# A change to a kernel

A Trainium2 kernel in raw Bass. Each change is traced through the code before it is run; then its result is given, and at the end why.

## The inputs

From the reference program:

~~~python
kernel_name = 'mk_conv_seq_d2_conv_nchw512_r2_3fd8e4'
~~~

The reference program's inputs, by name, type and shape:

~~~text
x: float32 [2, 256, 48, 48]
L0_conv_Wq: float32 [256, 256]
L0_conv_bq: float32 [256]
L0_conv_Wk: float32 [256, 256]
L0_conv_bk: float32 [256]
L0_conv_Wv: float32 [256, 256]
L0_conv_bv: float32 [256]
L0_conv_Wo: float32 [256, 256]
L0_conv_bo: float32 [256]
L0_conv_W1: float32 [1024, 256]
L0_conv_b1: float32 [1024]
L0_conv_g1: float32 [1024]
L0_conv_be1: float32 [1024]
L0_conv_W2: float32 [256, 1024]
L0_conv_b2: float32 [256]
L0_conv_g2: float32 [256]
L0_conv_be2: float32 [256]
L1_conv_g: float32 [1, 256, 1, 1]
L1_conv_w_qkv: float32 [768, 256]
L1_conv_w_out: float32 [256, 256]
L1_conv_b_out: float32 [256]
~~~

## The kernel

This version passes the check below. Parts that the changes do not touch are left out, as marked.

~~~python
from contextlib import ExitStack
import numpy as np
import concourse.bass as bass
from concourse import mybir
F32 = mybir.dt.float32
F32R = mybir.dt.float32r
I32 = mybir.dt.int32
ALU = mybir.AluOpType
ACT = mybir.ActivationFunctionType
AX = mybir.AxisListType
P = 128
B, C, N = 2, 256, 48 * 48
KC = C // P
HEADS, D = 8, 32
MLP = 1024
MT = MLP // P
TOPK = 64
BN_EPS = 1e-5
SCALE = float(D) ** -0.5
BANK = 512
PAIR = 2 * P
PAIRS = N // PAIR
MCH = N // P
ALL_PAIRS = B * HEADS * PAIRS
CHUNK = 36
CHUNKS = N // CHUNK
# ... lines 27 to 32 stand in the diff
TGROUPS = [(m, min(4, MCH - m)) for m in range(0, MCH, 4)]
NTG = len(TGROUPS)
def cols(start, n):
    return slice(start, start + n) if isinstance(start, int) else bass.ds(start, n)
class Tally:
    semaphore = None
def wait_alone(engine, semaphore, value):
    engine.wait_ge(semaphore, value)
    engine.sem_inc(Tally.semaphore, 1)
def constants(nc, ctx):
    sb = lambda name, shape, dt=F32: ctx.enter_context(nc.sbuf_tensor(name, shape, dt))
    k = {
        "ident": sb("ident", [P, P]),
        "ones": sb("ones", [P, P]),
# ... lines 47 to 50 left out
    with nc.Block() as block:
# ... lines 52 to 59 left out
        def _(dve):
            dve.memset(k["ones"][:, :], 1.0)
            dve.wait_ge(made, 2)
            for quadrant in range(4):
                rows = slice(D * quadrant, D * quadrant + D)
                dve.tensor_copy(k["add_up"][rows, :], k["ident"][rows, rows])
    return k
X_PIECES = [(0, 0, BANK), (0, BANK, N), (1, 0, N)]
def load_x(sync, xs, x, piece, loaded):
    b, first, end = X_PIECES[piece]
    for kc in range(KC):
        sync.dma_start(xs[:, kc, b, first:end], x[b, kc * P:kc * P + P, first:end]).then_inc(loaded[piece], 16)
def first_needed(c):
    return [n for n, (b, first, end) in enumerate(X_PIECES) if c * BANK <= b * N + first < c * BANK + BANK]
AHEAD_Q = 3
class Operands:
    def __init__(self, nc, ctx, layer):
        sb = lambda name, shape: ctx.enter_context(nc.sbuf_tensor(layer + name, shape, F32R))
        sem = lambda name: ctx.enter_context(nc.semaphore(layer + name))
        self.k_stack = [sb(f"k_stack{n}", [P, N]) for n in range(2)]
        self.q_ring = [sb(f"q_ring{n}", [P, PAIR]) for n in range(AHEAD_Q)]
        self.k_loaded = [sem(f"k_loaded{b}") for b in range(B)]
        self.q_loaded = [sem(f"q_loaded{n}") for n in range(AHEAD_Q)]
HEAD_TILES = B * MCH
# ... lines 84 to 94 left out
    for pair in range(AHEAD_Q):
        load_query_parts(sync, operands.q_ring, q_parts, 0, pair, operands.q_loaded)
def project_heads(nc, xs, w, w_loaded, operands, q_parts, k_parts, v_all, x=None, weights=None, biases=None):
    CW = BANK
    NCH = B * N // CW
    ctx = ExitStack()
    with ctx:
        layer = "p0_" if biases else "p1_"
        sb = lambda name, shape, dt=F32: ctx.enter_context(nc.sbuf_tensor(layer + name, shape, dt))
        sem = lambda name: ctx.enter_context(nc.semaphore(layer + name))
# ... lines 105 to 111 left out
        if biases:
            bias, bias_v = sb("bias", [P, 2, KC]), sb("bias_v", [P, C])
# ... lines 114 to 121 left out
        def _(sync):
            if biases:
# ... lines 124 to 128 left out
                sync.dma_start(bias[:, 0, :], b_k).then_inc(bias_loaded, 16)
                sync.dma_start(bias[:, 1, :], b_q).then_inc(bias_loaded, 16)
# ... lines 131 to 169 left out
        def _(act):
            if biases:
                act.wait_ge(bias_loaded, 48)
            for n, (c, t, oc) in enumerate(pieces):
# ... lines 174 to 176 left out
                if biases:
                    act.activation(high[n % SLOTS][:, :], ps[n % SLOTS][:, :], ACT.Identity,
                                   bias=bias[:, t, oc:oc + 1]).then_inc(high_ready, 1)
                else:
                    act.activation(high[n % SLOTS][:, :], ps[n % SLOTS][:, :], ACT.Copy).then_inc(high_ready, 1)
        @block.vector
        def _(dve):
            if biases:
                dve.wait_ge(bias_loaded, 48)
            for n, (c, t, oc) in enumerate(pieces):
                dve.wait_ge(high_ready, n + 1)
                high_n = high[n % SLOTS][:, :].bitcast(F32)
                if biases:
                    dve.scalar_tensor_tensor(rest[n % SLOTS][:, :], ps[n % SLOTS][:, :], bias[:, t, oc:oc + 1], high_n,
                                             ALU.add, ALU.subtract).then_inc(rest_ready, 1)
# ... lines 192 to 195 left out
                if biases:
                    dve.tensor_tensor(v_all[:, n, :], ps_v[n % 2][:, :], bias_v[:, :], ALU.add).then_inc(v_kept, 1)
                else:
                    dve.tensor_copy(v_all[:, n, :], ps_v[n % 2][:, :]).then_inc(v_kept, 1)
def attention_top(nc, cst, operands, q_parts, k_parts, v_all, o_all):
    ctx = ExitStack()
    with ctx:
        sb = lambda name, shape, dt=F32: ctx.enter_context(nc.sbuf_tensor("a_" + name, shape, dt))
        sem = lambda name: ctx.enter_context(nc.semaphore("a_" + name))
        k_stack, q_ring, k_loaded, q_loaded = (operands.k_stack, operands.q_ring, operands.k_loaded,
                                               operands.q_loaded)
        v_s = [sb(f"v{n}", [P, MCH, D]) for n in range(2)]
        scores_all = sb("scores", [P, 4, N])
# ... lines 209 to 222 stand in the diff
        ps_s = ctx.enter_context(nc.psum_tensor("a_ps_s", [P, 5 * BANK], F32))
        ps_t = [ctx.enter_context(nc.psum_tensor(f"a_ps_t{n}", [P, BANK], F32)) for n in range(2)]
        ps_o = ctx.enter_context(nc.psum_tensor("a_ps_o", [P, BANK], F32))
        O_COL, FLAG_COL = PAIR, PAIR + 2 * D
        v_ready = sem("v_ready")
# ... lines 228 to 234 stand in the diff
        weighed, parts_ready, added, o_kept = sem("weighed"), sem("parts_ready"), sem("added"), sem("o_kept")
        inverse_ready = sem("inverse_ready")
        HEAD_PAIRS = B * PAIRS
        block = ctx.enter_context(nc.Block())
        @block.sync
        def _(sync):
            load_key_parts(sync, k_stack, k_parts, 0, 1, k_loaded[1])
            def per_head(h, h_next):
                for pair in range(HEAD_PAIRS):
                    sync.wait_ge(scores_done, h * HEAD_TILES + 2 * pair + 2)
                    then = pair + AHEAD_Q
                    load_query_parts(sync, q_ring, q_parts, h if then < HEAD_PAIRS else h_next,
                                     then % HEAD_PAIRS, q_loaded)
                    if pair % PAIRS == PAIRS - 1:
                        b = pair // PAIRS
                        load_key_parts(sync, k_stack, k_parts, h_next, b, k_loaded[b])
            with sync.Fori(0, HEADS - 1) as h:
                per_head(h, h + 1)
            per_head(HEADS - 1, HEADS - 1)
            for n in range(AHEAD_Q):
                sync.wait_ge(q_loaded[n], 32 * (HEADS * HEAD_PAIRS // AHEAD_Q + 1))
            for b in range(B):
                sync.wait_ge(k_loaded[b], 64 * (HEADS + 1))
        @block.tensor
        def _(pe):
            pe.sem_inc(parts_ready, 1)
            pe.sem_inc(o_kept, 1)
            def score(s, h, tile, first=False):
                ahead, s = divmod(s, HEAD_TILES)
                b, pair = s // MCH, s // 2
                if s % 2 == 0:
                    pe.wait_ge(q_loaded[pair % AHEAD_Q],
                               (h + ahead) * (32 * HEAD_PAIRS // AHEAD_Q) + 32 * (pair // AHEAD_Q + 1))
                if s % MCH == 0:
                    pe.wait_ge(k_loaded[b], (h + ahead) * 64 + 64)
                if not first:
                    pe.wait_ge(scores_kept, tile)
                for c, n in SCOLS:
# ... lines 273 to 279 stand in the diff
                                        probs[s % 2][:, P * (m0 + m):P * (m0 + m) + P], cst["ident"][:, :])
                last.then_inc(turned, 1)
            def weigh(s, g, tile):
                pe.wait_ge(turned_kept, tile * NTG + g + 1)
                m0, n = TGROUPS[g]
                for m in range(m0, m0 + n):
                    rows = slice(D * (m % 4), D * (m % 4) + D)
                    last = pe.matmul(ps_o[rows, P * (s % 2):P * (s % 2) + P], v_s[s // MCH][:, m, :], probs_t[:, m, :],
# ... lines 288 to 299 stand in the diff
                for u in range(2):
                    last = pe.matmul(ps_o[:, O_COL + D * u:O_COL + D * u + D], parts[:, P * u:P * u + P],
                                     cst["add_up"][:, :], start=True, stop=True)
                last.then_inc(added, 1)
# ... lines 304 to 330 stand in the diff
                act.wait_ge(scores_done, tile + 1)
                act.activation(scores_all[:, s % 4, :], ps_s[:, 0:N], ACT.Copy).then_inc(scores_kept, 1)
            def exponentials(s, tile, parity):
                act.wait_ge(masked_ready, tile + 1)
                act.activation(probs[s % 2][:, :], probs[s % 2][:, :], ACT.Exp, scale=SCALE,
                               bias=minus_max[parity][:, s % 2:s % 2 + 1], accum_out=sums[:, s % 2:s % 2 + 1]
                               ).then_inc(probs_ready, 1)
            def keep_turned(s, g, tile):
                m0, n = TGROUPS[g]
                act.wait_ge(turned, tile * NTG + g + 1)
                act.activation(probs_t[:, m0:m0 + n, :],
                               ps_t[(NTG * s + g) % 2][:, 0:n * P].rearrange("p (m q) -> p m q", q=P),
                               ACT.Copy).then_inc(turned_kept, 1)
            def penalty(u, parity):
# ... lines 345 to 353 stand in the diff
                for u in range(2):
                    last = act.activation(o_all[:, s + u, cols(h * D, D)], ps_o[:, O_COL + D * u:O_COL + D * u + D],
                                          ACT.Identity, scale=one_by_sum[parity][:, u:u + 1])
# ... lines 357 to 362 stand in the diff
                penalty(u, 0)
# ... lines 364 to 383 stand in the diff
            pool.sem_inc(weighed, MCH + 1)
            with pool.Fori(0, HEADS) as h:
                for p in range(HEAD_PAIRS):
                    tile = h * HEAD_TILES + 2 * p
                    if p % PAIRS == 0:
                        b = p // PAIRS
                        wait_alone(pool, weighed, h * HEAD_TILES + b * MCH + 1)
                        pool.tensor_copy(v_s[b][:, :, :],
                                         v_all[:, b * MCH:b * MCH + MCH, cols(h * D, D)]).then_inc(v_ready, 1)
                    for u in range(2):
                        pool.wait_ge(penalty_ready, tile + u + 1)
                        pool.tensor_tensor(probs[u][:, :], scores_all[:, 2 * (p % 2) + u, :], probs[u][:, :],
                                           ALU.subtract).then_inc(masked_ready, 1)
        @block.vector
        def _(dve):
            at = {"n": 0}
            def counted(instruction):
                at["n"] += 1
                instruction.then_inc(dve_order, 1)
                return at["n"]
            after = lambda n: dve.wait_ge(dve_order, n)
# ... lines 405 to 510 stand in the diff
def project_out(nc, cst, xs, o_all, x, w_o, b_o, mlp_weights, next_sources):
    CW = BANK
    NCH = B * N // CW
    ctx = ExitStack()
    with ctx:
        sb = lambda name, shape, dt=F32: ctx.enter_context(nc.sbuf_tensor("r_" + name, shape, dt))
        sem = lambda name: ctx.enter_context(nc.semaphore("r_" + name))
        w, bias = sb("w", [P, KC, C]), sb("bias", [P, KC])
        a = [sb(f"a{n}", [P, KC, CW]) for n in range(2)]
        ps_t = [ctx.enter_context(nc.psum_tensor(f"r_ps_t{n}", [P, CW], F32)) for n in range(4)]
        ps = [ctx.enter_context(nc.psum_tensor(f"r_ps{n}", [P, CW], F32)) for n in range(4)]
        w_loaded, x_loaded = sem("w_loaded"), [sem(f"x_loaded{n}") for n in range(len(X_PIECES))]
# ... lines 523 to 526 left out
        def _(sync):
            sync.dma_start(w[:, :, :], w_o.rearrange("(k p) o -> p k o", p=P)).then_inc(w_loaded, 16)
            sync.dma_start(bias[:, :], b_o).then_inc(w_loaded, 16)
# ... lines 530 to 533 left out
        def _(pe):
            def turn(c):
                for kc in range(KC):
                    n = KC * c + kc
                    if n >= 4:
                        pe.wait_ge(a_ready, n - 3)
                    for m in range(4):
                        last = pe.transpose(ps_t[n % 4][:, P * m:P * m + P],
                                            o_all[:, 4 * c + m, P * kc:P * kc + P], cst["ident"][:, :])
                    last.then_inc(turned, 1)
            turn(0)
            pe.wait_ge(w_loaded, 32)
            for c in range(NCH):
                if c + 1 < NCH:
                    turn(c + 1)
# ... lines 549 to 558 left out
        def _(act):
            for c in range(NCH):
                if c >= 2:
                    act.wait_ge(proj_done, KC * (c - 1))
                for kc in range(KC):
                    n = KC * c + kc
                    act.wait_ge(turned, n + 1)
                    act.activation(a[c % 2][:, kc, :], ps_t[n % 4][:, :], ACT.Copy).then_inc(a_ready, 1)
        @block.vector
        def _(dve):
            dve.wait_ge(w_loaded, 32)
            for c in range(NCH):
                for piece in first_needed(c):
                    dve.wait_ge(x_loaded[piece], 16 * KC)
                for oc in range(KC):
# ... lines 574 to 576 left out
                    dve.scalar_tensor_tensor(x_c, ps[n % 4][:, :], bias[:, oc:oc + 1], x_c,
                                             ALU.add, ALU.add).then_inc(added, 1)
class MlpWeights:
    def __init__(self, nc, ctx):
        sb = lambda name, shape: ctx.enter_context(nc.sbuf_tensor("m_" + name, shape, F32))
        sem = lambda name: ctx.enter_context(nc.semaphore("m_" + name))
# ... lines 583 to 597 left out
def mlp(nc, cst, xs, x1, weights, w_2, next_sources):
    CW = BANK
    NCH = B * N // CW
    ctx = ExitStack()
    with ctx:
        sb = lambda name, shape, dt=F32: ctx.enter_context(nc.sbuf_tensor("m_" + name, shape, dt))
        sem = lambda name: ctx.enter_context(nc.semaphore("m_" + name))
# ... lines 605 to 608 left out
        norm, g_scaled = sb("norm", [P, B * MCH]), sb("g_scaled", [P, KC])
# ... lines 610 to 613 left out
        ps_o = ctx.enter_context(nc.psum_tensor("m_ps_o", [P, KC, BANK], F32))
# ... lines 615 to 639 left out
        def _(pe):
            def hidden(c):
                for mt in range(MT):
                    pe.wait_ge(hid_kept, c * MT + mt + 1)
                    for kc in range(KC):
                        last = pe.matmul(ps_h[mt % 4][:, :], w1_s[:, kc, P * mt:P * mt + P],
                                         xf[:, kc, cols(c * CW, CW)], start=kc == 0, stop=kc == KC - 1)
                    last.then_inc(hid_done, 1)
            pe.wait_ge(w1_loaded, 16)
            with pe.Fori(0, NCH) as c:
                hidden(c)
            pe.wait_ge(w2_loaded, 16)
            with pe.Fori(0, NCH) as c:
                for oc in range(KC):
                    pe.wait_ge(y_kept, c * KC + oc + 1)
                    for mt in range(MT):
                        if oc == 0:
                            pe.wait_ge(relu_done, c * MT + mt + 1)
                        last = pe.matmul(ps_o[:, oc, :], w2_s[:, mt, P * oc:P * oc + P], hid[:, c, mt, :],
# ... lines 659 to 675 left out
        def _(act):
            act.sem_inc(hid_kept, 4)
            act.sem_inc(y_kept, KC)
            act.wait_ge(vec_loaded, 16 * 7)
            with act.Fori(0, NCH) as c:
                for mt in range(MT):
                    act.wait_ge(hid_done, c * MT + mt + 1)
                    act.activation(hid[:, c, mt, :], ps_h[mt % 4][:, :], ACT.Identity,
                                   bias=vec["b_1"][:, mt:mt + 1]).then_inc(hid_kept, 1)
# ... lines 685 to 687 left out
            def relu(c):
                for mt in range(MT):
                    act.activation(hid[:, c, mt, :], hid[:, c, mt, :], ACT.Relu, scale=scale1[:, mt:mt + 1],
                                   bias=shift1[:, mt:mt + 1]).then_inc(relu_done, 1)
            def keep_y(c):
                for oc in range(KC):
                    act.wait_ge(y_done, c * KC + KC)
                    act.activation(hid[:, c, oc, :], ps_o[:, oc, :], ACT.Identity,
                                   bias=vec["b_2"][:, oc:oc + 1]).then_inc(y_kept, 1)
# ... lines 697 to 704 left out
            for c in range(NCH + 1):
                if c < NCH:
                    for kc in range(KC):
                        last = act.activation(hid[:, c, kc, :], hid[:, c, kc, :], ACT.Identity,
                                              scale=scale2[:, kc:kc + 1], bias=shift2[:, kc:kc + 1])
# ... lines 710 to 715 left out
            act.activation(norm[:, :], ps_o[:, 0, 0:B * MCH], ACT.Sqrt).then_inc(norm_ready, 1)
# ... lines 717 to 726 left out
        def _(dve):
# ... lines 728 to 732 left out
            def batchnorm(blocks, stats, mean, gamma, beta, scale, shift, var_ready, dev_ready, ready, order):
# ... lines 734 to 737 left out
                dve.tensor_scalar(mean[:, :, 1], mean[:, :, 1], BN_EPS, None, ALU.add).then_inc(var_ready, 1)
                dve.wait_ge(dev_ready, 1)
                dve.reciprocal(scale[:, :], mean[:, :, 1]).then_inc(bn_order, 1)
                dve.wait_ge(bn_order, order + 2)
                dve.tensor_tensor(scale[:, :], scale[:, :], gamma[:, :], ALU.mult).then_inc(bn_order, 1)
                dve.wait_ge(bn_order, order + 3)
                dve.tensor_tensor(shift[:, :], mean[:, :, 0], scale[:, :], ALU.mult).then_inc(bn_order, 1)
# ... lines 745 to 753 left out
            with dve.Fori(0, NCH) as c:
                for oc in range(KC):
                    dve.wait_ge(y_kept, c * KC + oc + 1 + KC)
                    dve.bn_stats(stats2[:, oc, cols(c * 6, 6)], hid[:, c, oc, :]).then_inc(stats_ready, 1)
# ... lines 758 to 761 left out
            for c in range(NCH):
                dve.wait_ge(y_scaled, c + 1)
                dve.tensor_tensor(hid[:, c, 0:KC, :], hid[:, c, 0:KC, :], xf[:, :, c * CW:c * CW + CW],
                                  ALU.add).then_inc(x1_ready, 1)
# ... lines 766 to 776 left out
def attention_full(nc, cst, operands, q_parts, k_parts, v_all, o_all):
    ctx = ExitStack()
    with ctx:
        sb = lambda name, shape, dt=F32: ctx.enter_context(nc.sbuf_tensor("b_" + name, shape, dt))
        sem = lambda name: ctx.enter_context(nc.semaphore("b_" + name))
# ... lines 782 to 786 left out
        minus_max = [sb(f"minus_max{n}", [P, 1]) for n in range(3)]
# ... lines 788 to 792 left out
        ps_o = ctx.enter_context(nc.psum_tensor("b_ps_o", [P, BANK], F32))
        v_ready = sem("v_ready")
        scores_done, shifted_ready, soft_ready = sem("scores_done"), sem("shifted_ready"), sem("soft_ready")
        turned, kept_by_dve, kept_by_act = sem("turned"), sem("kept_by_dve"), sem("kept_by_act")
        weighed, parts_ready, added, o_ready = sem("weighed"), sem("parts_ready"), sem("added"), sem("o_ready")
        inverse_ready = sem("inverse_ready")
        BY_DVE, BY_ACT = 2, NTG - 2
        HEAD_PAIRS = B * PAIRS
        block = ctx.enter_context(nc.Block())
        @block.sync
        def _(sync):
            load_key_parts(sync, k_stack, k_parts, 0, 1, k_loaded[1])
            def per_head(h, h_next):
                for pair in range(HEAD_PAIRS):
                    sync.wait_ge(scores_done, h * HEAD_TILES + 2 * pair + 2)
# ... lines 808 to 816 left out
            for n in range(AHEAD_Q):
                sync.wait_ge(q_loaded[n], 32 * (HEADS * HEAD_PAIRS // AHEAD_Q + 1))
            for b in range(B):
                sync.wait_ge(k_loaded[b], 64 * (HEADS + 1))
        @block.gpsimd
        def _(pool):
            pool.sem_inc(weighed, PAIRS + 1)
            with pool.Fori(0, HEADS) as h:
                for b in range(B):
                    wait_alone(pool, weighed, h * HEAD_PAIRS + b * PAIRS + 1)
                    pool.tensor_copy(v_s[b][:, :, :],
                                     v_all[:, b * MCH:b * MCH + MCH, cols(h * D, D)]).then_inc(v_ready, 1)
        @block.tensor
        def _(pe):
            pe.sem_inc(kept_by_act, BY_ACT)
            pe.sem_inc(o_ready, 1)
            pe.sem_inc(parts_ready, 1)
            def score(s, h, tile, first=False):
                ahead, s = divmod(s, HEAD_TILES)
                b, pair = s // MCH, s // 2
                if s % 2 == 0:
                    pe.wait_ge(q_loaded[pair % AHEAD_Q],
                               (h + ahead) * (32 * HEAD_PAIRS // AHEAD_Q) + 32 * (pair // AHEAD_Q + 1))
                if s % MCH == 0:
                    pe.wait_ge(k_loaded[b], (h + ahead) * 64 + 64)
                if not first:
                    pe.wait_ge(shifted_ready, tile)
                for c, n in SCOLS:
                    last = pe.matmul(ps_s[:, c:c + n], q_ring[pair % AHEAD_Q][:, P * (s % 2):P * (s % 2) + P],
                                     k_stack[b][:, c:c + n], start=True, stop=True)
                last.then_inc(scores_done, 1)
            def turn(s, g, tile):
                if g < BY_DVE:
                    pe.wait_ge(kept_by_act, tile * BY_ACT + g + BY_ACT - 1)
                elif g < 2 * BY_DVE:
                    pe.wait_ge(kept_by_dve, tile * BY_DVE + g - 1)
                else:
                    pe.wait_ge(kept_by_act, tile * BY_ACT + g - 2 * BY_DVE + 1 + BY_ACT)
                m0, n = TGROUPS[g]
                for m in range(n):
                    last = pe.transpose(ps_t[(NTG * s + g) % 2][:, P * m:P * m + P],
                                        soft[s % 3][:, P * (m0 + m):P * (m0 + m) + P], cst["ident"][:, :])
                last.then_inc(turned, 1)
            def weigh(p, g, pair, h):
                if g == 0:
                    pe.wait_ge(parts_ready, pair + 1)
                    pe.wait_ge(o_ready, pair + 1)
                    if p % PAIRS == 0:
                        pe.wait_ge(v_ready, h * B + p // PAIRS + 1)
                if g < BY_DVE:
                    pe.wait_ge(kept_by_dve, pair * (2 * BY_DVE) + BY_DVE + g + 1)
                else:
                    pe.wait_ge(kept_by_act, pair * (2 * BY_ACT) + BY_ACT + g - BY_DVE + 1 + BY_ACT)
                m0, n = TGROUPS[g]
                for m in range(m0, m0 + n):
                    rows = slice(D * (m % 4), D * (m % 4) + D)
                    last = pe.matmul(ps_o[rows, 0:PAIR], v_s[p // PAIRS][:, m, :], soft_t[p % 2][:, m, :],
                                     start=m < 4, stop=m + 4 >= MCH)
                if g == NTG - 1:
                    last.then_inc(weighed, 1)
# ... lines 877 to 905 left out
        def _(act):
            def exponentials(s, tile):
                act.wait_ge(shifted_ready, tile + 1)
                act.activation(soft[s % 3][:, :], soft[s % 3][:, :], ACT.Exp, scale=-1.0,
                               bias=minus_max[s % 3][:, 0:1], accum_out=sums[s % 2][:, 0:1]).then_inc(soft_ready, 1)
# ... lines 911 to 928 left out
        def _(dve):
            def shift(s, tile):
                dve.wait_ge(scores_done, tile + 1)
                dve.tensor_scalar(soft[s % 3][:, :], ps_s[:, 0:N], -SCALE, None, ALU.mult, ALU.min,
                                  accum_out=minus_max[s % 3][:, 0:1]).then_inc(shifted_ready, 1)
# ... lines 934 to 959 left out
def output(nc, cst, o_all, x1, w_out, b_out, out):
# ... lines 961 to 963 left out
    with ctx:
        sb = lambda name, shape, dt=F32: ctx.enter_context(nc.sbuf_tensor("o_" + name, shape, dt))
        sem = lambda name: ctx.enter_context(nc.semaphore("o_" + name))
        w, bias = sb("w", [P, KC, C]), sb("bias", [P, KC])
# ... lines 968 to 992 left out
        def _(pe):
            pe.wait_ge(w_loaded, 32)
            def turn(c):
                for kc in range(KC):
                    n = KC * c + kc
                    if n >= 4:
                        pe.wait_ge(a_ready, n - 3)
                    for m in range(4):
                        last = pe.transpose(ps_t[n % 4][:, P * m:P * m + P],
                                            o_all[:, 4 * c + m, P * kc:P * kc + P], cst["ident"][:, :])
                    last.then_inc(turned, 1)
# ... lines 1004 to 1036 left out
def build(nc, t, out):
# ... lines 1038 to 1041 left out
    with ctx:
        cst = constants(nc, ctx)
# ... lines 1044 to 1065 left out
def per_partition(v, rows=P):
# ... lines 1067 to 1094 left out
~~~

## The check

Each version is built for the chip and then run in the instruction-level simulator with its race detector on. The run must end, and the outputs must be finite and agree with the reference within bounds. A version can fail by a data race, a semaphore race, a deadlock, NaN or inf, wrong values, a read of memory that it has not written, or a refusal by the build. The simulator fills memory that was never written with NaN and refuses most reads of bytes that still belong to an earlier tile. The race detector takes semaphore waits and drains, with what follows from them, as order. Queue order serves between TensorE's matmuls and transposes, except in the row-tile case below; on another engine it does not order a compute instruction's write after an earlier compute instruction's read, whatever the distance. It also counts as data races, when nothing orders them, two engines on one PSUM bank and 32-partition quadrant, reads included; two matmuls from different row tiles of one tiling mode into one bank and quadrant; and two Pool instructions in which different Q7 cores both read or both write the same 16 partitions, the cores being counted from each operand's start partition. A wait on an engine's compute instruction covers its earlier compute instructions. Most reads of SBUF or PSUM bytes last written under another tensor's name are refused, padding included.

## Change 1, to the kernel above

~~~diff
--- before.py
+++ after.py
@@ -27,6 +27,9 @@
 KEEP = 3
 REST = 8
 ROUNDS = TOPK // 8
+WINDOW = 24
+FIRST_GUESS = 0.5326
+AIM, STEP = 52, 0.0026
 LOWEST = -3.0e38
 STEEP = 2.0 ** 60
 SCOLS = [(c, min(BANK, N - c)) for c in range(0, N, BANK)]
@@ -209,14 +212,22 @@
         probs = [sb(f"probs{n}", [P, N]) for n in range(2)]
         probs_t = sb("probs_t", [P, MCH, P])
         scratch = sb("scratch", [P, N])
-        top8 = sb("top8", [P, 2, CHUNKS + REST, 8])
-        best, eight = sb("best", [P, 2, TOPK]), sb("eight", [P, 8])
-        missed, beyond = sb("missed", [P, 2, 2]), sb("beyond", [P, 2])
+        top8 = [sb(f"top8{n}", [P, 2, CHUNKS + REST, 8]) for n in range(2)]
+        below = sb("below", [P, 2, (CHUNKS + REST) * KEEP])
+        best, eight = sb("best", [P, 2, WINDOW]), sb("eight", [P, 8])
+        kth, bound = sb("kth", [P, 2]), sb("bound", [P, 1])
+        weighted, compared = sb("weighted", [P, 2, CHUNKS, 2]), sb("compared", [P, 2, CHUNKS, KEEP])
+        minus_first, balance = sb("minus_first", [P, 2]), sb("balance", [P, 2])
+        factor, guess = sb("factor", [P, 2]), sb("guess", [P, 2])
+        above_guess, place = sb("above_guess", [P, 2]), sb("place", [P, 2])
+        places, picked = sb("places", [P, WINDOW]), sb("picked", [P, 2, WINDOW])
+        extremes, beyond = sb("extremes", [P, 2, 2]), sb("beyond", [P, 2])
+        doubt = sb("doubt", [P, 2])
         flag, flag_t, flags = sb("flag", [P, D]), sb("flag_t", [P, D]), sb("flags", [1, P])
-        any_missed, any_above = sb("any_missed", [1, 1], I32), sb("any_above", [1, 1], I32)
+        any_doubt, any_above = sb("any_doubt", [1, 3], I32), sb("any_above", [1, 1], I32)
         steep_kth = [sb(f"steep_kth{n}", [P, 2]) for n in range(2)]
         minus_max = [sb(f"minus_max{n}", [P, 2]) for n in range(2)]
-        above = sb("above", [P, 2])
+        above = sb("above", [P, 1])
         sums = sb("sums", [P, 2])
         one_by_sum = [sb(f"one_by_sum{n}", [P, 2]) for n in range(2)]
         parts = sb("parts", [P, PAIR])
@@ -228,7 +239,8 @@
         buffers_set = sem("buffers_set")
         scores_done, scores_kept = sem("scores_done"), sem("scores_kept")
         tops_taken, dve_order = sem("tops_taken"), sem("dve_order")
-        beyond_ready, beyond_counted, any_ready = sem("beyond_ready"), sem("beyond_counted"), sem("any_ready")
+        guess_steps, guess_ready = sem("guess_steps"), sem("guess_ready")
+        doubt_ready, doubt_counted, any_ready = sem("doubt_ready"), sem("doubt_counted"), sem("any_ready")
         kth_ready = sem("kth_ready")
         penalty_ready, masked_ready, probs_ready = sem("penalty_ready"), sem("masked_ready"), sem("probs_ready")
         turned, turned_kept = sem("turned"), sem("turned_kept")
@@ -273,7 +285,9 @@
                     last = pe.matmul(ps_s[:, c:c + n], q_ring[pair % AHEAD_Q][:, P * (s % 2):P * (s % 2) + P],
                                      k_stack[b][:, c:c + n], start=True, stop=True)
                 last.then_inc(scores_done, 1)
-            def turn(s, g):
+            def turn(s, g, tile):
+                if s % 2 == 1 or g >= 2:
+                    pe.wait_ge(turned_kept, tile * NTG + g - 1)
                 m0, n = TGROUPS[g]
                 for m in range(n):
                     last = pe.transpose(ps_t[(NTG * s + g) % 2][:, P * m:P * m + P],
@@ -288,12 +302,13 @@
                                      start=m < 4, stop=m + 4 >= MCH)
                 if g == NTG - 1:
                     last.then_inc(weighed, 1)
-            def count_beyond(pair):
-                pe.wait_ge(beyond_ready, pair + 1)
+            def count_doubts(pair):
+                pe.wait_ge(doubt_ready, pair + 1)
+                pe.matmul(ps_o[0:1, FLAG_COL:FLAG_COL + 2], cst["ones"][:, 0:1], doubt[:, :], start=True, stop=True)
                 for u in range(2):
-                    last = pe.matmul(ps_o[0:1, FLAG_COL:FLAG_COL + 1], beyond[:, u:u + 1], cst["ones"][:, 0:1],
+                    last = pe.matmul(ps_o[0:1, FLAG_COL + 2:FLAG_COL + 3], cst["ones"][:, 0:1], doubt[:, u:u + 1],
                                      start=u == 0, stop=u == 1)
-                last.then_inc(beyond_counted, 1)
+                last.then_inc(doubt_counted, 1)
             def add_quadrants(pair):
                 pe.wait_ge(parts_ready, pair + 2)
                 pe.wait_ge(o_kept, pair + 1)
@@ -304,27 +319,39 @@
             score(0, 0, 0, first=True)
             for s in range(1, 5):
                 score(s, 0, s)
-            count_beyond(0)
+            count_doubts(0)
             with pe.Fori(0, HEADS) as h:
                 for p in range(HEAD_PAIRS):
                     pair, tile = h * HEAD_PAIRS + p, h * HEAD_TILES + 2 * p
-                    for u in range(2):
-                        s = 2 * p + u
-                        pe.wait_ge(probs_ready, tile + u + 1)
-                        turn(s, 0)
-                        turn(s, 1)
-                        score(s + 5, h, tile + u + 5)
-                        if u == 0:
-                            if p % PAIRS == 0:
-                                pe.wait_ge(v_ready, h * B + p // PAIRS + 1)
-                            pe.wait_ge(parts_ready, pair + 1)
-                        for g in range(NTG):
-                            weigh(s, g, tile + u)
-                            if g + 2 < NTG:
-                                turn(s, g + 2)
-                        if u == 0:
-                            count_beyond(pair + 1)
+                    s = 2 * p
+                    pe.wait_ge(probs_ready, tile + 1)
+                    turn(s, 0, tile)
+                    turn(s, 1, tile)
+                    score(s + 5, h, tile + 5)
+                    if p % PAIRS == 0:
+                        pe.wait_ge(v_ready, h * B + p // PAIRS + 1)
+                    pe.wait_ge(parts_ready, pair + 1)
+                    weigh(s, 0, tile)
+                    turn(s, 2, tile)
+                    turn(s, 3, tile)
+                    weigh(s, 1, tile)
+                    turn(s, 4, tile)
+                    weigh(s, 2, tile)
+                    weigh(s, 3, tile)
+                    pe.wait_ge(probs_ready, tile + 2)
+                    turn(s + 1, 0, tile + 1)
+                    weigh(s, 4, tile)
+                    count_doubts(pair + 1)
+                    turn(s + 1, 1, tile + 1)
+                    turn(s + 1, 2, tile + 1)
+                    weigh(s + 1, 0, tile + 1)
+                    turn(s + 1, 3, tile + 1)
+                    weigh(s + 1, 1, tile + 1)
+                    turn(s + 1, 4, tile + 1)
+                    for g in range(2, NTG):
+                        weigh(s + 1, g, tile + 1)
                     add_quadrants(pair)
+                    score(s + 6, h, tile + 6)
         @block.scalar
         def _(act):
             def keep_scores(s, tile):
@@ -345,9 +372,23 @@
                 act.activation(probs[u][:, :], scores_all[:, 2 * parity + u, :], ACT.Relu, scale=-STEEP,
                                bias=steep_kth[parity][:, u:u + 1]).then_inc(penalty_ready, 1)
             def keep_any(pair):
-                act.wait_ge(beyond_counted, pair + 1)
-                act.activation(any_missed[:, :].bitcast(F32), ps_o[0:1, FLAG_COL:FLAG_COL + 1],
+                act.wait_ge(doubt_counted, pair + 1)
+                act.activation(any_doubt[:, :].bitcast(F32), ps_o[0:1, FLAG_COL:FLAG_COL + 3],
                                ACT.Copy).then_inc(any_ready, 1)
+            def guess_place(u, pair, parity):
+                step = (2 * pair + u) * 3
+                act.wait_ge(tops_taken, 2 * pair + u + 1)
+                act.activation(weighted[:, u, :, :], top8[parity][:, u, 0:CHUNKS, 0:2], ACT.Identity,
+                               scale=-FIRST_GUESS / CHUNKS, accum_out=minus_first[:, u:u + 1]).then_inc(guess_steps, 1)
+                act.wait_ge(guess_steps, step + 1)
+                act.activation(compared[:, u, :, :], top8[parity][:, u, 0:CHUNKS, 0:KEEP], ACT.Sign,
+                               bias=minus_first[:, u:u + 1], accum_out=balance[:, u:u + 1]).then_inc(guess_steps, 1)
+                act.wait_ge(guess_steps, step + 2)
+                act.activation(factor[:, u:u + 1], balance[:, u:u + 1], ACT.Copy, scale=-STEP / 2,
+                               bias=-(1.0 + STEP * (CHUNKS * KEEP / 2 - AIM))).then_inc(guess_steps, 1)
+                act.wait_ge(guess_steps, step + 3)
+                act.activation(guess[:, u:u + 1], factor[:, u:u + 1], ACT.Identity,
+                               scale=minus_first[:, u:u + 1]).then_inc(guess_ready, 1)
             def finish(s, h, pair, parity):
                 act.wait_ge(inverse_ready, pair + 1)
                 act.wait_ge(added, pair + 1)
@@ -357,6 +398,8 @@
                 last.then_inc(o_kept, 1)
             for s in range(4):
                 keep_scores(s, s)
+            for u in range(2):
+                guess_place(u, 0, 0)
             keep_any(0)
             act.wait_ge(kth_ready, 1)
             for u in range(2):
@@ -364,20 +407,28 @@
             with act.Fori(0, HEADS) as h:
                 for p in range(HEAD_PAIRS):
                     pair, tile, s, parity = h * HEAD_PAIRS + p, h * HEAD_TILES + 2 * p, 2 * p, p % 2
+                    guess_place(0, pair + 1, 1 - parity)
                     exponentials(s, tile, parity)
                     keep_scores(s + 4, tile + 4)
-                    for g in range(NTG):
-                        keep_turned(s, g, tile)
+                    guess_place(1, pair + 1, 1 - parity)
+                    keep_turned(s, 0, tile)
+                    keep_turned(s, 1, tile)
+                    exponentials(s + 1, tile + 1, parity)
+                    keep_turned(s, 2, tile)
+                    keep_turned(s, 3, tile)
+                    keep_turned(s, 4, tile)
+                    keep_scores(s + 5, tile + 5)
                     keep_any(pair + 1)
-                    exponentials(s + 1, tile + 1, parity)
-                    keep_scores(s + 5, tile + 5)
+                    keep_turned(s + 1, 0, tile + 1)
+                    keep_turned(s + 1, 1, tile + 1)
                     act.wait_ge(kth_ready, pair + 2)
                     penalty(0, 1 - parity)
-                    for g in range(NTG):
-                        keep_turned(s + 1, g, tile + 1)
+                    keep_turned(s + 1, 2, tile + 1)
+                    keep_turned(s + 1, 3, tile + 1)
+                    keep_turned(s + 1, 4, tile + 1)
+                    penalty(1, 1 - parity)
                     act.wait_ge(weighed, tile + MCH + 3)
                     act.activation(parts[:, :], ps_o[:, 0:PAIR], ACT.Copy).then_inc(parts_ready, 1)
-                    penalty(1, 1 - parity)
                     finish(s, h, pair, parity)
         @block.gpsimd
         def _(pool):
@@ -405,106 +456,135 @@
             def chunk_tops(tile, s, between=lambda c: None):
                 wait_alone(dve, scores_kept, tile + 1)
                 for c in range(CHUNKS):
-                    last = dve.max(top8[:, s % 2, c, :], scores_all[:, s % 4, CHUNK * c:CHUNK * c + CHUNK])
+                    last = dve.max(top8[s // 2 % 2][:, s % 2, c, :], scores_all[:, s % 4, CHUNK * c:CHUNK * c + CHUNK])
                     if c < CHUNKS - 1:
                         between(c)
                 last.then_inc(tops_taken, 1)
-            def select(pair):
-                at["n"] = 0
+            def prepare(pair, tops):
+                wait_alone(dve, tops_taken, 2 * pair + 1)
+                counted(dve.max(tops[:, 0, CHUNKS:CHUNKS + REST, 0], tops[:, 0, 0:CHUNKS, KEEP:8]))
                 wait_alone(dve, tops_taken, 2 * pair + 2)
+                counted(dve.max(tops[:, 1, CHUNKS:CHUNKS + REST, 0], tops[:, 1, 0:CHUNKS, KEEP:8]))
+                counted(dve.tensor_reduce(extremes[:, :, :], tops[:, :, 0:CHUNKS, 0:8:7].rearrange("p u c k -> p u k c"),
+                                          AX.X, ALU.max))
+            def select(pair, tops):
+                candidates = lambda u: tops[:, u, :, 0:KEEP]
+                below_of = lambda u: below[:, u, :].rearrange("p (c k) -> p c k", k=KEEP)
+                marks_of = lambda u: scratch[:, 0:(CHUNKS + REST) * KEEP].rearrange("p (c k) -> p c k", k=KEEP)
+                after(at["n"])
+                wait_alone(dve, guess_ready, 2 * pair + 2)
                 written = [0, 0]
                 for u in range(2):
-                    written[u] = counted(dve.max(top8[:, u, CHUNKS:CHUNKS + REST, 0], top8[:, u, 0:CHUNKS, KEEP:8]))
-                counted(dve.tensor_reduce(missed[:, :, 0], top8[:, :, 0:CHUNKS, 7], AX.X, ALU.max))
-                after(written[1])
-                counted(dve.tensor_reduce(missed[:, :, 1], top8[:, :, CHUNKS + REST - 1, 0:1], AX.X, ALU.max))
-                for r in range(ROUNDS):
+                    rows = counted(dve.tensor_scalar(below_of(u), candidates(u), guess[:, u:u + 1], None, ALU.is_ge,
+                                                     ALU.add, accum_out=above_guess[:, u:u + 1]))
+                counted(dve.tensor_tensor(beyond[:, :], extremes[:, :, 1], tops[:, :, CHUNKS + REST - 1, 0], ALU.max))
+                after(rows)
+                for u in range(2):
+                    written[u] = counted(dve.scalar_tensor_tensor(below_of(u), candidates(u), guess[:, u:u + 1],
+                                                                  candidates(u), ALU.is_lt, ALU.mult))
+                counted(dve.tensor_scalar(place[:, :], above_guess[:, :], -1.0, TOPK - 1.0, ALU.mult, ALU.add))
+                for r in range(WINDOW // 8):
                     found = [0, 0]
                     for u in range(2):
                         after(written[u])
-                        found[u] = counted(dve.max(best[:, u, 8 * r:8 * r + 8], top8[:, u, :, 0:KEEP]))
-                    if r < ROUNDS - 1:
+                        found[u] = counted(dve.max(best[:, u, 8 * r:8 * r + 8], below[:, u, :]))
+                    if r < WINDOW // 8 - 1:
                         for u in range(2):
                             after(found[u])
-                            written[u] = counted(dve.match_replace(top8[:, u, :, 0:KEEP], best[:, u, 8 * r:8 * r + 8],
-                                                                   top8[:, u, :, 0:KEEP], LOWEST))
-            def any_of(marks, stage):
+                            written[u] = counted(dve.match_replace(below[:, u, :], best[:, u, 8 * r:8 * r + 8],
+                                                                   below[:, u, :], LOWEST))
+                for u in range(2):
+                    after(found[u])
+                    picked_u = counted(dve.scalar_tensor_tensor(picked[:, u, :], places[:, :], place[:, u:u + 1],
+                                                                best[:, u, :], ALU.is_equal, ALU.mult,
+                                                                accum_out=kth[:, u:u + 1]))
+                after(picked_u)
+                dve.scalar_tensor_tensor(doubt[:, :], beyond[:, :], 0.0, kth[:, :], ALU.max,
+                                         ALU.is_ge).then_inc(doubt_ready, 1)
+            def any_of(stage):
                 if stage == 0:
-                    return dve.tensor_reduce(flag[:, 0:1], marks, AX.X, ALU.max)
+                    return dve.transpose(flag_t[:, :], flag[:, :])
                 if stage == 1:
-                    return dve.transpose(flag_t[:, :], flag[:, :])
-                if stage == 2:
                     for q in range(4):
                         last = dve.tensor_copy(flags[:, D * q:D * q + D], flag_t[D * q:D * q + 1, :])
                     return last
                 return dve.tensor_reduce(any_above[:, :], flags[:, :], AX.X, ALU.max)
-            def mark_beyond(c):
-                if c == 1:
-                    after(at["n"])
-                    counted(dve.tensor_reduce(beyond[:, :], missed[:, :, :], AX.X, ALU.max))
-                if c == 3:
-                    after(at["n"])
-                    dve.tensor_tensor(beyond[:, :], beyond[:, :], best[:, :, TOPK - 1],
-                                      ALU.is_gt).then_inc(beyond_ready, 1)
+            def count_again(parity, u):
+                dve.tensor_scalar(bound[:, :], kth[:, cols(u, 1)], 0.0, LOWEST, ALU.is_le, ALU.mult)
+                dve.drain()
+                dve.tensor_tensor(bound[:, :], bound[:, :], kth[:, cols(u, 1)], ALU.add)
+                dve.drain()
+                dve.tensor_scalar(scratch[:, :], scores_all[:, cols(u + 2 * parity, 1), :], bound[:, 0:1], None,
+                                  ALU.is_gt, ALU.add, accum_out=above[:, :])
+                dve.drain()
+                dve.tensor_scalar(flag[:, 0:1], above[:, :], TOPK - 0.5, None, ALU.is_gt)
+                for stage in range(3):
+                    dve.drain()
+                    any_of(stage)
+                dve.drain()
+            def rounds_again(parity, u):
+                dve.tensor_copy(scratch[:, :], scores_all[:, cols(u + 2 * parity, 1), :])
+                with dve.Fori(0, ROUNDS) as r:
+                    dve.drain()
+                    dve.max(eight[:, :], scratch[:, :])
+                    dve.drain()
+                    dve.match_replace(scratch[:, :], eight[:, :], scratch[:, :], LOWEST)
+                dve.drain()
+                dve.tensor_copy(kth[:, cols(u, 1)], eight[:, 7:8])
+                dve.drain()
             def hand_on(pair, parity):
+                after(at["n"])
                 dve.sem_clear(dve_order)
+                at["n"] = 0
                 wait_alone(dve, any_ready, pair + 1)
-                doubtful = dve.value_load(any_missed[0:1, 0:1], min_val=0, max_val=0x44000000)
+                doubtful = dve.value_load(any_doubt[0:1, 2:3], min_val=0, max_val=0x44000000)
                 with dve.If(doubtful > 0):
-                    for u in range(2):
-                        dve.tensor_scalar(scratch[:, :], scores_all[:, 2 * parity + u, :],
-                                          best[:, u, TOPK - 1:TOPK], None, ALU.is_gt, ALU.add,
-                                          accum_out=above[:, u:u + 1])
-                        dve.drain()
-                    dve.tensor_scalar(above[:, :], above[:, :], TOPK - 0.5, None, ALU.is_gt)
-                    for stage in range(4):
-                        dve.drain()
-                        any_of(above[:, :], stage)
+                    with dve.Fori(0, 2) as u:
+                        doubtful_u = dve.value_load(any_doubt[0:1, cols(u, 1)], min_val=0, max_val=0x44000000)
+                        with dve.If(doubtful_u > 0):
+                            count_again(parity, u)
+                            again = dve.value_load(any_above[0:1, 0:1], min_val=0, max_val=1)
+                            with dve.If(again > 0):
+                                rounds_again(parity, u)
                     dve.drain()
-                    again = dve.value_load(any_above[0:1, 0:1], min_val=0, max_val=1)
-                    with dve.If(again > 0):
-                        with dve.Fori(0, 2) as u:
-                            dve.tensor_copy(scratch[:, :], scores_all[:, cols(u + 2 * parity, 1), :])
-                            with dve.Fori(0, ROUNDS) as r:
-                                dve.drain()
-                                dve.max(eight[:, :], scratch[:, :])
-                                dve.drain()
-                                dve.tensor_copy(best[:, cols(u, 1), cols(r * 8, 8)], eight[:, :])
-                                dve.match_replace(scratch[:, :], eight[:, :], scratch[:, :], LOWEST)
-                            dve.drain()
-                    dve.drain()
-                dve.tensor_scalar(steep_kth[parity][:, :], best[:, :, TOPK - 1], STEEP, None, ALU.mult)
-                dve.tensor_scalar(minus_max[parity][:, :], best[:, :, 0], -SCALE, None,
+                dve.tensor_scalar(steep_kth[parity][:, :], kth[:, :], STEEP, None, ALU.mult)
+                dve.tensor_scalar(minus_max[parity][:, :], extremes[:, :, 0], -SCALE, None,
                                   ALU.mult).then_inc(kth_ready, 1)
             def invert_sums(tile, pair, parity):
                 wait_alone(dve, probs_ready, tile + 2)
                 dve.reciprocal(one_by_sum[parity][:, :], sums[:, :]).then_inc(inverse_ready, 1)
             dve.memset(flag[:, :], 0.0)
-            dve.memset(top8[:, :, CHUNKS:CHUNKS + REST, 1:KEEP], LOWEST).then_inc(buffers_set, 1)
+            for n in range(2):
+                dve.memset(top8[n][:, :, CHUNKS:CHUNKS + REST, 1:KEEP], LOWEST)
+            for n in range(WINDOW):
+                last = dve.memset(places[:, n:n + 1], float(n))
+            last.then_inc(buffers_set, 1)
             dve.wait_ge(buffers_set, 1)
-            def pair_step(pair, tile, p, first=False, last=False):
+            def pair_step(pair, tile, p, before=2):
+                def between(c):
+                    if c == 7 and before > 0:
+                        select(pair - 1, top8[(p - 1) % 2])
+                    if c == 19 and before > 0:
+                        hand_on(pair - 1, (p - 1) % 2)
+                        if before > 1:
+                            invert_sums(tile - 4, pair - 2, p % 2)
+                chunk_tops(tile, 2 * p, between)
                 chunk_tops(tile + 1, 2 * p + 1)
-                select(pair)
-                after(at["n"])
-                def between(c):
-                    mark_beyond(c)
-                    if c == 60 and not first:
-                        invert_sums(tile - 2, pair - 1, (p - 1) % 2)
-                if last:
-                    for c in (1, 3, 60):
-                        between(c)
-                else:
-                    chunk_tops(tile + 2, 2 * p + 2, between)
-                hand_on(pair, p % 2)
-            chunk_tops(0, 0)
-            pair_step(0, 0, 0, first=True)
+                prepare(pair, top8[p % 2])
+            for p in range(2):
+                pair_step(p, 2 * p, p, before=p)
             with dve.Fori(0, HEADS - 1) as h:
-                for p in range(1, HEAD_PAIRS + 1):
+                for p in range(2, HEAD_PAIRS + 2):
                     pair_step(h * HEAD_PAIRS + p, h * HEAD_TILES + 2 * p, p)
-            for p in range(1, HEAD_PAIRS):
-                pair_step((HEADS - 1) * HEAD_PAIRS + p, (HEADS - 1) * HEAD_TILES + 2 * p, p,
-                          last=p == HEAD_PAIRS - 1)
-            dve.sem_inc(beyond_ready, 1)
+            for p in range(2, HEAD_PAIRS):
+                pair_step((HEADS - 1) * HEAD_PAIRS + p, (HEADS - 1) * HEAD_TILES + 2 * p, p)
+            select(ALL_PAIRS - 1, top8[1])
+            dve.wait_ge(doubt_ready, ALL_PAIRS)
+            dve.sem_inc(tops_taken, 2)
+            invert_sums(HEADS * HEAD_TILES - 4, ALL_PAIRS - 2, 0)
+            hand_on(ALL_PAIRS - 1, 1)
+            dve.wait_ge(any_ready, ALL_PAIRS)
+            dve.sem_inc(doubt_ready, 1)
             dve.wait_ge(penalty_ready, 2 * ALL_PAIRS)
             dve.sem_inc(kth_ready, 1)
             invert_sums(HEADS * HEAD_TILES - 2, ALL_PAIRS - 1, 1)
~~~

### Trace

1. Hunks in order.
 - New constants WINDOW 24, FIRST_GUESS, AIM, STEP.
 - SBUF: top8 doubled; new below, kth, bound, weighted, compared, guess, place, places, picked, extremes, doubt; best shrinks; any_doubt is [1,3]; above is [P,1].
 - Semaphores: guess_steps, guess_ready, doubt_ready, doubt_counted.
 - PE: turn waits on turned_kept; count_doubts writes ps_o row 0, columns 320 to 322; the pair loop is interleaved anew, with score(s+6) at its end.
 - ACT: keep_any, guess_place, new loop order, penalty(1) moved ahead of parts.
 - DVE: prepare, select, count_again, rounds_again, hand_on, pair_step, tail.

2. Space. top8 adds 2·72·8·4 = 4608 bytes, below 1728, weighted 1024, compared 1536, places and picked 288, best loses 320, small ones about 100: about 9 KB. The scope in `build` is left out, so the total cannot be formed. Nothing printed shows an overflow.

3. ps_t reuse. With T = 5·tile+g, `turn` overwrites bank T%2, last read by keep T-2, so turned_kept must reach T-1. The line `pe.wait_ge(turned_kept, tile * NTG + g - 1)` gives exactly that. Even s with g 0 or 1 has no wait, but weigh(s-1,4) waited for 5·tile. Tile 0 has no predecessor. Closed.

4. probs_t has one copy. Does keep_turned(s+1,g) overwrite what weigh(s,g) still reads? turn(s+1,0) follows weigh(s,0..3), and turn(s+1,1..4) follow weigh(s,4). ACT waits on `turned`, and TensorE completes in order. Closed. penalty(0) writes probs[0] after keep_turned(s,4), penalty(1) writes probs[1] after keep_turned(s+1,4); all turns of those tiles are covered.

5. ps_o is one bank. The Trainium skill's PSUM page says that a start clears the bits of the whole bank in its quadrant. count_doubts sits after weigh(s,4), which closes the s group, and before weigh(s+1,0), which opens the next; no group is open. Inside it, column 322 starts at u=0 and adds at u=1 with nothing between. On collision, keep_any reads quadrant 0, and weigh(s+1,0) waits for keep_turned(s+1,0), issued on ACT after keep_any. finish(pair-1) precedes keep_turned(s,0), which weigh(s,0) awaits. add_quadrants waits for parts_ready. No overlap remains.

6. dve_order counts. prepare leaves 3; select waits for 3 and counts on; hand_on waits for all, clears, sets 0; prepare leaves 3 again. The Fori body is entered and left at 3. pair_step(0) has no select and leaves 3. The clear has no pending increment.

7. Same-engine DVE hazards. above_guess and the first below write: `after(rows)` covers both. place and beyond are followed by later counted waits. kth is waited for through picked_u. max and match_replace alternate with after(). Is extremes overwritten by prepare(q) while hand_on(q-1) reads it? prepare's wait on tops_taken 2q+1 covers everything up to the last max of chunk_tops(2q), hand_on included. The same waits cover kth, best and top8.

8. guess_place. Steps 3(2·pair+u)+1, +2, +3 match three increments per call. Could it overwrite guess or minus_first in use? guess_place(0,q) waits for tops_taken 2q+1, signalled after select(q-1), which waited for guess_ready 2q. For q=1 that is tops_taken 3, after select(0). ACT reads only chunks 0 to 63 of top8, while prepare writes 64 to 71. top8[q%2] is rewritten only at q+2.

9. Values. balance = 2g-192, so factor = -(1+STEP(g-52)) and guess is positive for a positive first guess. below keeps candidates under the guess and zeros the others. place = 63 - above_guess; outside 0 to 23 nothing matches and kth = 0. doubt tests max(beyond,0) >= kth, so kth <= 0 is always doubtful. count_again turns such a bound into LOWEST, 2304 scores exceed it, and rounds_again recomputes kth. A positive kth with beyond below it is exact. extremes index 1 is chunk element 7 from `0:8:7`, index 0 the maximum. REST rows 1:KEEP are memset in both buffers, and places are all written before buffers_set.

10. Doubt flags. Counts reach 256.0 = 0x43800000, below the 0x44000000 bound. any_doubt is rewritten after doubt_counted for the next pair, hence after select(q+1), behind hand_on(q)'s loads. doubt itself is rewritten after any_ready. In the branches each dependent pair has a drain, and rounds_again drains before the next max. The doubt matmuls have one output row and 128 input rows.

11. scores_all. keep_scores(s+4) overwrites the slot of tile s after exponentials(s), whose masked_ready follows Pool's read, the penalty and kth_ready, so DVE's reads too. The u=1 slot follows exponentials(s+1). sums and one_by_sum: finish waits for inverse_ready before the next exponentials.

12. Progress, middle pair i. ACT guess_place(·,i+1) needs chunk tops 2i+2 and 2i+3, whose scores were kept in iteration i-1. PE count_doubts(i+1) needs select(i+1), inside chunk_tops(2i+4) at c=7, which needs keep_scores(2i+4), issued earlier in ACT iteration i, and guess_ready 2i+4, also earlier. hand_on(i+1) needs keep_any(i+1), ahead of the kth_ready wait. finish(i) needs invert_sums(i) in pair_step(i+2), right after hand_on(i+1). No cycle. First: pair_step(1) runs select(0) with guess_ready 2 and hand_on(0) with any_ready 1, supplied before ACT's loop.

13. Tail. tops_taken reaches 288+2 = 290, enough for guess_place(·,144); the wait on doubt_ready 144 protects guess. invert_sums(142) needs probs_ready 286, given in ACT iteration 142. hand_on(143) needs any_ready 144. doubt_ready becomes 145 and kth_ready 145 after penalty_ready 288. The last inversion needs probs_ready 288. Scores run to tile 292.

14. Operands. Engines and memories are legal as printed. Less certain are accum_out on scalar_tensor_tensor, the [P,1,N] input of tensor_scalar against a [P,N] output, and value_load at a register column; no printed line refuses them.

15. Weighing. No fault is found. The riskiest new access is guess_place's overwrite of guess and minus_first while they may be in use; it is closed by `act.wait_ge(tops_taken, 2 * pair + u + 1)`. The forecast is a pass, with residual doubt over operand forms and space.

Verdict before the run: it passes the check (chance of passing: 79 in 100).

### Result

The version passed the check. It also gave the right result on a Trainium2 chip.

## Why change 1 passed

A near version failed with a data race:

~~~text
PsumBankConflict: PSUM bank conflict (core 0): PE WRITE(a_ps_o) and the earlier Activation READ(a_ps_o) both use PSUM bank 7, partitions 0-31, and nothing orders them: the earlier instruction is Activation instruction #70 and engine PE is only synchronized with Activation instructions through #69.
Prior Instruction I-3864 : ACT Activation wait:S[a_doubt_counted]>=R[Activation_tmp_3861] out=[dt.float32@a_any_doubt_set:[[3, 1], [1, 3]]] in=[dt.float32@a_ps_o_set+320:[[512, 1], [1, 3]], 0, 1, 0] func=ActivationFunctionType.Copy  update:S[a_any_ready]++1
[cut]
~~~

From that version to this one:

~~~diff
--- before.py
+++ after.py
@@ -329,22 +329,23 @@
                     turn(s, 1, tile)
                     score(s + 5, h, tile + 5)
-                    turn(s, 2, tile)
-                    turn(s, 3, tile)
                     if p % PAIRS == 0:
                         pe.wait_ge(v_ready, h * B + p // PAIRS + 1)
                     pe.wait_ge(parts_ready, pair + 1)
                     weigh(s, 0, tile)
+                    turn(s, 2, tile)
+                    turn(s, 3, tile)
                     weigh(s, 1, tile)
                     turn(s, 4, tile)
+                    weigh(s, 2, tile)
+                    weigh(s, 3, tile)
                     pe.wait_ge(probs_ready, tile + 2)
                     turn(s + 1, 0, tile + 1)
-                    for g in range(2, NTG):
-                        weigh(s, g, tile)
+                    weigh(s, 4, tile)
                     count_doubts(pair + 1)
                     turn(s + 1, 1, tile + 1)
                     turn(s + 1, 2, tile + 1)
                     weigh(s + 1, 0, tile + 1)
+                    turn(s + 1, 3, tile + 1)
                     weigh(s + 1, 1, tile + 1)
-                    turn(s + 1, 3, tile + 1)
                     turn(s + 1, 4, tile + 1)
                     for g in range(2, NTG):
@@ -418,10 +419,10 @@
                     keep_turned(s, 4, tile)
                     keep_scores(s + 5, tile + 5)
+                    keep_any(pair + 1)
                     keep_turned(s + 1, 0, tile + 1)
-                    keep_any(pair + 1)
                     keep_turned(s + 1, 1, tile + 1)
-                    keep_turned(s + 1, 2, tile + 1)
                     act.wait_ge(kth_ready, pair + 2)
                     penalty(0, 1 - parity)
+                    keep_turned(s + 1, 2, tile + 1)
                     keep_turned(s + 1, 3, tile + 1)
                     keep_turned(s + 1, 4, tile + 1)
~~~

The tightest place is PSUM bank 7, `a_ps_o`. `count_doubts(pair + 1)` writes row 0, columns 320 to 322. `keep_any(pair + 1)` reads them on ScalarE, and `weigh(s + 1, 0, tile + 1)` then writes partitions 0-31 of the same bank.

That matmul's guard is `pe.wait_ge(turned_kept, tile * NTG + g + 1)`. For the first pair the value is 1·5+0+1 = 6, met by `keep_turned(s + 1, 0, tile + 1)`. Of ScalarE's instructions, the wait covers only that one and those before it. Here `keep_any(pair + 1)` stands just ahead of that `keep_turned`, so the wait covers the read.

The near version had the two in the opposite order. Its message says PE was synchronized through #69, while the read of `a_ps_o` into `a_any_doubt` was #70. So #69 is likely `keep_turned(s + 1, 0, tile + 1)`, and the PE write is likely `weigh(s + 1, 0, tile + 1)`. The message does not name the writer.

The deciding rule is in the check and in the message: two engines on one bank and quadrant need an order, disjoint columns included. The Trainium skill's PSUM page measured such collisions on trn2 as a hardware error. The near version on a chip: not run.

The trace in hindsight. The forecast was right. Step 5 decided it: it named the collision of `keep_any` with `weigh(s+1,0)` and closed it by the wait for `keep_turned(s+1,0)`, "issued on ACT after keep_any", which is the order the near version lacked. Step 15 named the overwrite of `guess` and `minus_first` as the riskiest access; that one is real and closed, though the near version's run points to the bank.

Recounted: 8864 bytes from the listed buffers, 2g-192, 256.0, and 290, 286 and 145 in the tail all hold.

Step 2 rested on the left-out scope in `build`, and step 14 left three operand forms open. The build and the chip result settle that the space suffices and that those forms are accepted.

To carry over. When evacuations on ScalarE are reordered, check for each PSUM bank read that waits or drains still order it before the next TensorE write into that bank and quadrant, even when the columns differ: for instance, that it is, or is issued before, the ScalarE instruction whose semaphore TensorE waits for ahead of that write.
